# A change to a kernel

A Trainium2 kernel in raw Bass. Each change is traced through the code before it is run; then its result is given, and at the end why.

## The inputs

From the reference program:

~~~python
kernel_name = 'mk_xattn_ffn_d1_seqx_r4_2b3bef'
~~~

The reference program's inputs, by name, type and shape:

~~~text
x: float32 [8, 512, 512]
ctx_2048: float32 [8, 1601, 512]
L0_xattn_wq: float32 [512, 512]
L0_xattn_bq: float32 [512]
L0_xattn_wkv: float32 [1024, 512]
L0_xattn_bkv: float32 [1024]
L0_xattn_wp: float32 [512, 512]
L0_xattn_bp: float32 [512]
L0_ffn_w_gate: float32 [512, 8]
L0_ffn_wi_0: float32 [8, 512, 256]
L0_ffn_wi_1: float32 [8, 512, 256]
L0_ffn_wo: float32 [8, 256, 512]
~~~

## The kernel

This version passes the check below. Parts that the changes do not touch are left out, as marked.

~~~python
import itertools
from contextlib import ExitStack, contextmanager
import concourse.bass as bass
from concourse import mybir
F32 = mybir.dt.float32
F16 = mybir.dt.float16
BF16 = mybir.dt.bfloat16
I32 = mybir.dt.int32
U32 = mybir.dt.uint32
ALU = mybir.AluOpType
ACT = mybir.ActivationFunctionType
AX = mybir.AxisListType
P = 128
B, N, C = 8, 512, 512
M = 1601
H, DH = 16, 32
E, TOPK, FF = 8, 2, 256
CC = C // P
QT = N // P
HB = P // DH
NBLK = H // HB
KT = -(-M // P)
TAIL = M - (KT - 1) * P
VC = 2 * DH + 1
WSCALE = 64.0
EPS = 1e-5
ROUND = 12582912.0
QMAX = 127.0
@contextmanager
def phase(nc):
    with ExitStack() as held:
        sems = []
        def sem(name):
            sems.append(held.enter_context(nc.semaphore(name)))
            return sems[-1]
        with nc.Block() as block:
            yield block, sem
        for s in sems:
            nc.gpsimd.sem_clear(s)
        nc.all_engine_barrier()
class Steps:
    def __init__(self, eng, sem):
        self.eng, self.sem, self.n = eng, sem, 0
    def __call__(self, ins):
        self.n += 1
        ins.then_inc(self.sem, 1)
        self.eng.wait_ge(self.sem, self.n)
def sbuf(nc, held, name, shape, dt):
    return held.enter_context(nc.sbuf_tensor(name, shape, dt))
def banks(nc, held, names, dt=F32):
    n = 512 if dt == F32 else 1024
    return [held.enter_context(nc.psum_tensor(x, [P, n], dt)) for x in names]
def make_constants(nc, held):
    k = {
        "id32": sbuf(nc, held, "id32", [P, P], F32),
        "id16": sbuf(nc, held, "id16", [P, P], F16),
        "idb": sbuf(nc, held, "idb", [P, P], BF16),
        "ones": sbuf(nc, held, "ones", [P, P], F32),
    }
    with phase(nc) as (block, sem):
        filled, cut = sem("filled"), sem("cut")
        @block.gpsimd
        def _(pool):
            pool.memset(k["ones"][:, :], 1.0).then_inc(filled, 1)
            pool.wait_ge(filled, 1)
            pool.affine_select(out=k["id32"][:, :], in_=k["ones"][:, :], compare_op=ALU.is_equal, fill=0.0,
                               base=0, pattern=[[-1, P]], channel_multiplier=1).then_inc(cut, 1)
        @block.vector
        def _(dve):
            dve.wait_ge(cut, 1)
            dve.tensor_copy(k["id16"][:, :], k["id32"][:, :])
            dve.tensor_copy(k["idb"][:, :], k["id32"][:, :])
    return k
def inverse_std(dve, done, var, std, rstd, tmp):
    done(dve.reciprocal(rstd, std))
    done(dve.tensor_tensor(tmp, rstd, rstd, ALU.mult))
    done(dve.scalar_tensor_tensor(out=tmp, in0=var, scalar=EPS, in1=tmp, op0=ALU.add, op1=ALU.mult))
    done(dve.tensor_scalar(tmp, tmp, -0.5, 1.5, ALU.mult, ALU.add))
    done(dve.tensor_tensor(rstd, rstd, tmp, ALU.mult))
ROUNDS = 4
TERMS = 3
GROUP = 2
GROUPS = -(-KT // GROUP)
SLOTS = HB * GROUPS
UNITS = B * NBLK
LAST = UNITS * SLOTS
LAG = 3
NP = 4
KEY_CUTS = [0, 512, 896, 1280, M]
RANGE_TILES = [range(KEY_CUTS[r] // P, -(-KEY_CUTS[r + 1] // P)) for r in range(4)]
STACK_CUTS = [0, KEY_CUTS[3], M]
LATE_GROUP = KEY_CUTS[3] // (GROUP * P)
JOB_ORDER = [("k", 0), ("k", 1), ("v", 0), ("k", 2), ("v", 1), ("k", 3), ("v", 2), ("v", 3)]
FIRST_ORDER = [("k", 0), ("k", 1), ("k", 2), ("v", 0), ("v", 1), ("k", 3), ("v", 2), ("v", 3)]
FIRST_JOBS = [28, 31, 34, 37, 39, 43, 45, 47]
FIRST_QUERIES = [29, 36, 38, 40]
FIRST_CONTEXT = [10, 16, 26, 40]
NRAW = 4
BANKS = 3
SUM_LOW, SUM_HIGH = 0.5, float(2 ** 20)
OUT_HIGH = 1e30
TT = B * N // P
TILES = (B * N * TOPK + E * (P - 1)) // P
assert B * N * TOPK % P == 0
def group_tiles(g):
    return range(GROUP * g, min(GROUP * g + GROUP, KT))
def rows_of(kt):
    return P if kt < KT - 1 else TAIL
def steps_of(job):
    kind, _, r = job
    width = KEY_CUTS[r + 1] - KEY_CUTS[r] if kind == "k" else P
    return [width] * (TERMS * CC * (1 if kind == "k" else len(RANGE_TILES[r])))
OUT_SLOTS = dict(load=-6, bias=-2, round=0, ints=3, turn=6, stats=22)
OUT_SLOTS_END = dict(load=0, bias=4, round=0, ints=1, turn=2, stats=8)
NORM_SLOTS = dict(centre=0, high=1, low=2, xn_turn=7, xn_store=6)
NORM_SLOTS_END = dict(centre=0, high=1, low=2, xn_turn=3, xn_store=3)
QUANT_SLOTS = dict(q_round=0, q_ints=3, q_turn=6)
QUANT_SLOTS_FIRST = dict(q_round=0, q_ints=1, q_turn=2)
FOLLOWS = {
    "gate": dict(logits=1), "project": dict(y=1, x2=2, x2_store=8), "turn": dict(turned=1, project=4),
    "xn_turn": dict(xn_copy=1, gate=4), "q_turn": dict(q_turned=1), "q_project": dict(q_u=1, q_high=4, q_low=5, q_store=8),
    "wp_turn": dict(wp_copy=1), "wp_row": dict(wp_spread=1),
}
FOLLOWS_END = {
    "gate": dict(logits=1), "project": dict(y=1, x2=2, x2_store=3), "turn": dict(turned=1, project=2),
    "xn_turn": dict(xn_copy=1, gate=2), "q_turn": dict(q_turned=1), "q_project": dict(q_u=1, q_high=2, q_low=3, q_store=5),
    "wp_turn": dict(wp_copy=1), "wp_row": dict(wp_spread=1),
}
FIRST, END = -64, LAST + 48
class Plan:
    def __init__(self):
        self.table = {}
        for b in range(B):
            main = b > 0
            at = NBLK * (b - 1) * SLOTS if main else FIRST
            self.put("q_load", b, 0, at)
            self.put("q_aggregate", b, 0, at + (14 if main else 9))
            self.put("q_norm", b, 0, at + (15 if main else 9))
            self.put("q_scales", b, 0, at + (34 if main else 20))
            if main:
                self.put("sx_store", b, 0, at + 36)
                self.put("sx_load", b, 0, at + 43)
            for m in range(QT):
                self.put("q_stats", b, m, at + (6 + 2 * m if main else 6))
                self.put("q_centre", b, m, at + (24 + 2 * m if main else 13))
                self.put("q_amax", b, m, at + (27 + 2 * m if main else 18))
                for name, d in (QUANT_SLOTS if main else QUANT_SLOTS_FIRST).items():
                    self.put(name, b, m, at + d + (36 + 12 * m if main else 21 + m))
            for kb in range(NBLK):
                self.put("q_project", b, kb, at + (82 + 4 * kb if main else FIRST_QUERIES[kb]))
            at = NBLK * (b + 1) * SLOTS
            main = b + 1 < B
            self.put("scales", b, 0, at + (26 if main else 10))
            self.put("aggregate", b, 0, at + (88 if main else 29))
            self.put("norm", b, 0, at + (88 if main else 29))
            for m in range(QT):
                self.put("amax", b, m, at + (18 + 2 * m if main else 6 + m))
                for name, d in (OUT_SLOTS if main else OUT_SLOTS_END).items():
                    self.put(name, b, m, at + d + (28 + 12 * m if main else 11 + 3 * m))
                for name, d in (NORM_SLOTS if main else NORM_SLOTS_END).items():
                    self.put(name, b, m, at + d + (100 + 8 * m if main else 30 + 3 * m))
            for r in range(4):
                for c in range(CC):
                    at = (NBLK * b - 2) * SLOTS + 14 + 7 * r + (0, 2, 3, 5)[c] if b else FIRST + FIRST_CONTEXT[r]
                    self.put("context", b, CC * r + c, at)
                    self.put("context_load", b, CC * r + c, at - 6 if b else FIRST + (0, 4, 12, 42)[r])
        slices = {}
        self.end = {}
        for u in range(UNITS):
            new = [(kind, u, r) for kind, r in (JOB_ORDER if u else FIRST_ORDER)]
            if u == 0:
                for job in new:
                    at = FIRST + FIRST_JOBS[new.index(job)]
                    slices.setdefault(at, []).extend((job, m) for m in range(len(steps_of(job))))
                    self.end[job] = at
                continue
            at = (u - 1) * SLOTS
            load = [len(group_tiles(s % GROUPS)) for s in range(SLOTS)]
            total = sum(sum(steps_of(job)) for job in new)
            slot_end = [sum(load[:s + 1]) * total / sum(load) for s in range(SLOTS)]
            spent = 0
            for job in new:
                for m, step in enumerate(steps_of(job)):
                    spent += step
                    s = at + min(sum(e < spent - 0.5 for e in slot_end), SLOTS - 1)
                    slices.setdefault(s, []).append((job, m))
                self.end[job] = s
        for job, s in self.end.items():
            self.put(job[0] + "_ends", job[1], job[2], s + 1)
            if job[0] == "k" and job[2] >= 2:
                self.put("stack", job[1], job[2] - 2, s + 3)
        for v in range(UNITS):
            self.put("normalise", v, 0, (v + 1) * SLOTS + (16 if v % NBLK == 2 else 5))
            self.put("queries", v, 0, (v - 1) * SLOTS + 16 if v else FIRST + 35)
        for name, x in (("small", 5), ("wq_scale", 11), ("wq_ints", 19), ("wq_turn", 20), ("wq_copy", 27), ("sx_turn", 21),
                        ("sx_copy", 26), ("kv_high_k", 17), ("kv_low_k", 25), ("kv_high_v", 30), ("kv_low_v", 33),
                        ("wp_scale", 48), ("wp_ints", 50), ("wp_row", 50)):
            self.put(name, 0, 0, FIRST + x)
        for half in range(2):
            self.put("wp_turn", 0, half, FIRST + 52 + half)
        self.work, self.bank, self.turn, self.finish = {}, {}, {}, {}
        free_from, count = [FIRST] * BANKS, [0] * BANKS
        waiting, alone_until = [], FIRST
        def start(job, until):
            n = min(range(BANKS), key=lambda n: free_from[n])
            self.bank[job], self.turn[job] = n, count[n]
            count[n] += 1
            free_from[n] = until
        for s in range(FIRST, END):
            inside = 0 <= s < LAST
            for job, m in slices.get(s, []):
                if m == 0:
                    assert min(free_from) <= s, (job, s)
                    start(job, self.end[job] + (3 if inside else 2))
                self.work.setdefault(s, []).append((job, m))
                if m == len(steps_of(job)) - 1:
                    self.finish[job] = len(self.finish) + 1
            for kind in FOLLOWS:
                waiting += [(kind, b, m) for b, m in self.at(kind, s)]
            while waiting and min(free_from) <= s and (not inside or alone_until <= s):
                job = waiting.pop(0)
                start(job, s + (4 if inside else 2))
                alone_until = s + 4
                self.finish[job] = len(self.finish) + 1
                self.work.setdefault(s, []).append((job, None))
                for name, d in (FOLLOWS if inside else FOLLOWS_END)[job[0]].items():
                    self.put(name, job[1], job[2], s + d)
        assert not waiting
    def put(self, name, b, m, s):
        assert FIRST <= s < END, (name, b, m, s)
        self.table.setdefault((name, s), []).append((b, m))
    def at(self, name, s):
        return self.table.get((name, s), [])
def attention_pass(nc, k, t):
    plan = Plan()
    with phase(nc) as (block, sem):
        scores, shifted, lows, used = (sem("a_" + x) for x in ("scores", "exp", "lows", "used"))
        projected, highs = sem("a_projected"), sem("a_highs")
        free = [sem(f"a_free{n}") for n in range(BANKS)]
        keys_in = [[sem(f"a_keys_in{h}{n}") for n in range(2)] for h in range(2)]
        queries_in = [sem(f"a_queries_in{n}") for n in range(2)]
        ctx_in = [sem(f"a_ctx_in{n}") for n in range(NRAW)]
        ctx_high, ctx_split = sem("a_ctx_high"), sem("a_ctx_split")
        out_copied, inverted, out_step, out_ready, dve_step = (
            sem("a_" + x) for x in ("out_copied", "inverted", "out_step", "out_ready", "dve_step"))
        x_in = [sem(f"a_x_in{n}") for n in range(2)]
        measured, q_measured, padded = sem("a_measured"), sem("a_q_measured"), sem("a_padded")
        rounded, o_ints, biased, x2_ready, rooted, centred, xn_high, xn_low = (
            sem("a_" + x) for x in ("rounded", "o_ints", "biased", "x2_ready", "rooted", "centred", "xn_high", "xn_low"))
        x2_out = [sem(f"a_x2_out{m}") for m in range(QT)]
        xn_out = [sem(f"a_xn_out{n}") for n in range(2)]
        q_in, q_rooted, q_centred, q_scaled, q_rounded, q_ints, q_high, q_low, sx_out, sx_in = (
            sem("a_" + x) for x in ("q_in", "q_rooted", "q_centred", "q_scaled", "q_rounded", "q_ints", "q_high",
                                    "q_low", "sx_out", "sx_in"))
        q_out = [sem(f"a_q_out{n}") for n in range(2)]
        scaled = sem("a_scaled")
        first_split = sem("a_first_split")
        first_in, first_keys = [sem(f"a_first_in{n}") for n in range(CC)], sem("a_first_keys")
        biases_in, rows_in, biases, gate_high, kv_in, kv_high, kv_low = (
            sem("a_" + x) for x in ("biases_in", "rows_in", "biases", "gate_high", "kv_in", "kv_high", "kv_low"))
        wq_in, wq_rounded, wq_ints, wq_turned, wq_copied, wp_in, wp_rounded, wp_ints, sx_cut, sx_turned, sx_made = (
            sem("a_" + x) for x in ("wq_in", "wq_rounded", "wq_ints", "wq_turned", "wq_copied", "wp_in", "wp_rounded",
                                    "wp_ints", "sx_cut", "sx_turned", "sx_made"))
        kv_raw = t["p"]
        wq_raw, wp_raw = t["o_full"]
        sx_diag, wp_diag = (t["x_in"][n][:, :].rearrange("p (t n) -> p t n", t=QT) for n in range(2))
        w_q = [[t["p_low"][2 * n + half][:, :].bitcast(BF16).rearrange("p (t c) -> p t c", t=2) for half in range(2)]
               for n in range(2)]
        wq_ps = t["ps_s"][0][:, :].bitcast(BF16).rearrange("p (c o) -> p c o", c=CC)
        def high_of(kind, u, r):
            return 8 * u + (JOB_ORDER if u else FIRST_ORDER).index((kind, r)) + 1
        def wait_matmuls(eng, job):
            eng.wait_ge(projected, plan.finish[job])
        def wait_freed(eng, job):
            eng.wait_ge(free[plan.bank[job]], plan.turn[job] + 1)
        def freed(job):
            return free[plan.bank[job]]
        def bank(job):
            return t["ps_p"][plan.bank[job]]
        def token_rows(a, b, m):
            return a[(b * QT + m) * P:(b * QT + m + 1) * P, :]
        def wait_split(eng, count):
            if count <= CC:
                eng.wait_ge(first_split, count)
            else:
                eng.wait_ge(ctx_split, count - CC)
        def load_context(eng, b, n, landed):
            p = b * 4 * CC + n
            r, c = n // CC, n % CC
            a, e = KEY_CUTS[r], KEY_CUTS[r + 1]
            if p >= NRAW:
                wait_split(eng, p - NRAW + 1)
            eng.dma_start(t["ctx_raw"][p % NRAW][:, 0:e - a],
                          t["ctx_t"][b, c * P:(c + 1) * P, a:e]).then_inc(landed[p % NRAW], 16)
        def stack_keys(eng, u, h, heads, landed):
            wait_freed(eng, ("k", u, 2 + h))
            a, e = STACK_CUTS[h], STACK_CUTS[h + 1]
            for j in heads:
                for s in range(TERMS):
                    eng.dma_start(t["k_stack"][u % 2][s * DH:(s + 1) * DH, j, a:e],
                                  t["k_parts"][j * DH:(j + 1) * DH, s % 2, a:e]).then_inc(landed, 16)
        def wait_keys(eng, u, h):
            by_pool = TERMS * HB // 2 if u % 2 == 0 and h == 0 else 0
            eng.wait_ge(keys_in[h][u % 2], 16 * (TERMS * HB * (u // 2 + 1) - by_pool))
            if u == 0 and h == 0:
                eng.wait_ge(first_keys, 16 * by_pool)
        def context_low(eng, b, n):
            r, c = n // CC, n % CC
            a, e = KEY_CUTS[r], KEY_CUTS[r + 1]
            p = b * 4 * CC + n
            eng.wait_ge(ctx_high, p + 1)
            eng.tensor_tensor(t["ctx"][:, 1, c, a:e], t["ctx_raw"][p % NRAW][:, 0:e - a], t["ctx"][:, 0, c, a:e],
                              ALU.subtract).then_inc(ctx_split if p >= CC else first_split, 1)
        @block.sync
        def _(sp):
            def load_queries(v):
                sp.wait_ge(q_out[v % 2], 32 * (v // 2 + 1))
                if v >= 2:
                    sp.wait_ge(scores, SLOTS * (v - 1))
                b, kb = v // NBLK, v % NBLK
                for s in range(TERMS):
                    sp.dma_start(t["q_stack"][v % 2][s * DH:(s + 1) * DH, :, :],
                                 t["q_t"][1 if s == 2 else 0, kb, :, b * N:(b + 1) * N]
                                 .rearrange("(j d) n -> d j n", d=DH)).then_inc(queries_in[v % 2], 16)
            for s in range(FIRST, END):
                for b, _ in plan.at("q_load", s):
                    if b >= 1:
                        for n in range(2):
                            sp.wait_ge(q_out[n], 32 * (NBLK // 2) * b)
                    sp.dma_start(t["xm"][:, :, :],
                                 t["x"][b * N:(b + 1) * N, :].rearrange("(t p) c -> p t c", p=P)).then_inc(q_in, 16)
                    if b == 0:
                        sp.dma_start(wq_raw[:, :, :], t["wq"].rearrange("(t p) c -> p t c", p=P)).then_inc(wq_in, 16)
                        for part in range(2):
                            for c in range(CC):
                                sp.dma_start(kv_raw[c][:, part * C:(part + 1) * C],
                                             t["wkv_t"][c * P:(c + 1) * P, part * C:(part + 1) * C]).then_inc(kv_in, 16)
                for u, h in plan.at("stack", s):
                    stack_keys(sp, u, h, range(HB) if u or h else range(HB // 2), keys_in[h][u % 2])
                for v, _ in plan.at("queries", s):
                    load_queries(v)
                for b, n in plan.at("context_load", s):
                    if b or n >= CC:
                        load_context(sp, b, n, ctx_in)
                    if b == 0 and n == 2 * CC - 1:
                        sp.dma_start(wp_raw[:, :, :], t["wp"].rearrange("(t p) c -> p t c", p=P)).then_inc(wp_in, 16)
                for b, _ in plan.at("sx_store", s):
                    sp.wait_ge(q_scaled, 2 * b + 1)
                    with nc.allow_non_contiguous_dma(reason="one scale for each token"):
                        sp.dma_start(t["sx"][b * N:(b + 1) * N].rearrange("(t p) -> p t", p=P),
                                     t["q_scale"][:, :]).then_inc(sx_out, 16)
                for b, _ in plan.at("sx_load", s):
                    sp.wait_ge(sx_out, 16 * b)
                    wait_freed(sp, ("q_project", b - 1, NBLK - 1))
                    sp.dma_start(t["sx_row"][:, :],
                                 t["sx"][b * N:(b + 1) * N][None, :].to_broadcast([P, N])).then_inc(sx_in, 16)
                for b, kb in plan.at("q_store", s):
                    i = b * NBLK + kb
                    sp.wait_ge(q_low, i + 1)
                    sp.dma_start(t["q_t"][:, kb, :, b * N:(b + 1) * N].rearrange("s p n -> p s n"),
                                 t["q_parts"][i % 2][:, :, :]).then_inc(q_out[i % 2], 16)
                    sp.dma_start(t["q_full"][kb, :, b * N:(b + 1) * N], t["xm"][:, kb, :]).then_inc(q_out[i % 2], 16)
                for b, m in plan.at("load", s):
                    i = b * QT + m
# ... lines 365 to 380 left out
        def _(pe):
            def do_scores(s):
                v, j, g = s // SLOTS, s % SLOTS // GROUPS, s % GROUPS
                if s >= 2:
                    pe.wait_ge(shifted, s - 1)
                if s % SLOTS == 0:
                    wait_keys(pe, v, 0)
                    pe.wait_ge(queries_in[v % 2], 16 * TERMS * (v // 2 + 1))
                if s % SLOTS == LATE_GROUP:
                    wait_keys(pe, v, 1)
                for n, kt in enumerate(group_tiles(g)):
# ... lines 392 to 396 left out
            def begin(job):
                if plan.turn[job] >= 1:
                    pe.wait_ge(freed(job), plan.turn[job])
            def project_keys(job, m):
                _, u, r = job
                c, term = m // TERMS, m % TERMS
                w_part, x_part = (0, 0, 1)[term], (0, 1, 0)[term]
                c0, a, e = u % NBLK * P, KEY_CUTS[r], KEY_CUTS[r + 1]
                if m == 0:
                    begin(job)
                    if u == 0 and r == 0:
                        pe.wait_ge(kv_low, CC)
                    wait_split(pe, CC * (4 * (u // NBLK) + r + 1))
                mm = pe.matmul(bank(job)[:, 0:e - a], t["wkv"][:, w_part, c, c0:c0 + P], t["ctx"][:, x_part, c, a:e],
                               start=(m == 0), stop=(m == TERMS * CC - 1))
                if m == TERMS * CC - 1:
                    mm.then_inc(projected, 1)
            def project_values(job, m):
                _, u, r = job
                n, m = m // (TERMS * CC), m % (TERMS * CC)
                kt = RANGE_TILES[r][n]
                c0 = C + u % NBLK * P
                c, term = m // TERMS, m % TERMS
                w_part, x_part = (0, 0, 1)[term], (0, 1, 0)[term]
# ... lines 421 to 430 left out
            def turn_outputs(job):
                _, b, m = job
                begin(job)
                pe.wait_ge(o_ints, b * QT + m + 1)
                ps = bank(job)[:, :].bitcast(BF16)
                for c in range(CC):
                    mm = pe.transpose(ps[:, c * P:(c + 1) * P], t["oq"][:, c * P:(c + 1) * P], k["idb"][:, :])
                mm.then_inc(projected, 1)
            def project_outputs(job):
                _, b, m = job
                begin(job)
                wait_freed(pe, ("turn", b, m))
                for c in range(CC):
                    mm = pe.matmul(bank(job)[:, :], t["oq_t"][:, c, :], t["wp_t"][:, c, :], start=(c == 0),
                                   stop=(c == CC - 1))
                mm.then_inc(projected, 1)
            def turn_normed(job):
                _, b, m = job
                i = b * QT + m
                begin(job)
                pe.wait_ge(xn_low, i + 1)
                ps = bank(job)[:, :].bitcast(F16)
                for part in range(2):
                    for c in range(CC):
                        at = (part * CC + c) * P
                        mm = pe.transpose(ps[:, at:at + P], t["xn_parts"][i % 2][:, part, c * P:(c + 1) * P],
                                          k["id16"][:, :])
                mm.then_inc(projected, 1)
            def project_gate(job):
                _, b, m = job
                begin(job)
                wait_freed(pe, ("xn_turn", b, m))
                for part in range(2):
                    for c in range(CC):
                        mm = pe.matmul(bank(job)[:, 0:2 * E], t["xn_t"][(b * QT + m) % 2][:, part, c, :], t["gate"][:, c, :],
                                       start=(part == 0 and c == 0), stop=(part == 1 and c == CC - 1))
                mm.then_inc(projected, 1)
            def turn_queries(job):
                _, b, m = job
                begin(job)
                pe.wait_ge(q_ints, b * QT + m + 1)
                ps = bank(job)[:, :].bitcast(BF16)
                for c in range(CC):
                    mm = pe.transpose(ps[:, c * P:(c + 1) * P], t["xq"][:, c * P:(c + 1) * P], k["idb"][:, :])
                mm.then_inc(projected, 1)
            def project_queries(job):
                _, b, kb = job
                begin(job)
                if b == 0 and kb == 0:
                    pe.wait_ge(wq_copied, 1)
                wait_freed(pe, ("q_turn", b, QT - 1))
                for c in range(CC):
                    mm = pe.matmul(bank(job)[:, :], t["wq_t"][:, c, kb * P:(kb + 1) * P], t["xq_t"][:, c, :],
                                   start=(c == 0), stop=(c == CC - 1))
                mm.then_inc(projected, 1)
            def do_values(s):
                v, j, g = s // SLOTS, s % SLOTS // GROUPS, s % GROUPS
                head = s // GROUPS
                pe.wait_ge(lows, s + 1)
# ... lines 490 to 504 left out
            def turn_wp(job):
                _, _, half = job
                begin(job)
                pe.wait_ge(wp_ints, 2)
                ps = bank(job)[:, :].bitcast(BF16)
                for c in range(2):
                    for n in range(CC):
                        mm = pe.transpose(ps[:, c * C + n * P:c * C + (n + 1) * P],
                                          w_q[1][n // 2][:, n % 2, (2 * half + c) * P:(2 * half + c + 1) * P],
                                          k["idb"][:, :])
                mm.then_inc(projected, 1)
            def spread_wp(job):
                begin(job)
                pe.wait_ge(wp_rounded, 1)
                for n in range(CC):
                    mm = pe.matmul(bank(job)[:, n * P:(n + 1) * P], k["ones"][:, :], wp_diag[:, n, :], start=True,
                                   stop=True)
                mm.then_inc(projected, 1)
            for s in range(FIRST, END):
                if 0 <= s < LAST:
                    do_scores(s)
# ... lines 526 to 562 left out
        def _(act):
            def exponentials(s):
                g = s % GROUPS
                tiles = group_tiles(g)
                r = rows_of(tiles[-1])
                act.wait_ge(scores, s + 1)
                if s == 0:
                    act.wait_ge(kv_low, 2 * CC)
                if s >= NP:
                    act.wait_ge(used, s - NP + 1)
                act.activation(t["p"][s % NP][0:r, 0:len(tiles) * N], t["ps_s"][s % 2][0:r, 0:len(tiles) * N],
                               ACT.Exp, scale=float(DH) ** -0.5 / WSCALE).then_inc(shifted, 1)
            def keys_high(u, r):
                a, e = KEY_CUTS[r], KEY_CUTS[r + 1]
                wait_matmuls(act, ("k", u, r))
                if u == 0 and r == 0:
                    act.wait_ge(biases, 1)
                if u >= 1 and r == 0:
                    wait_keys(act, u - 1, 0)
                if u >= 1 and r == 3:
                    wait_keys(act, u - 1, 1)
                act.activation(t["k_parts"][:, 0, a:e], bank(("k", u, r))[:, 0:e - a], ACT.Identity,
                               bias=t["bk"][:, u % NBLK:u % NBLK + 1]).then_inc(highs, 1)
            def values_high(u, r):
                tiles = RANGE_TILES[r]
                wait_matmuls(act, ("v", u, r))
                if u >= 2 and r == 0:
                    act.wait_ge(used, SLOTS * (u - 1))
                act.copy(t["v"][u % 2][:, tiles[0]:tiles[-1] + 1, :, :].rearrange("p t h c -> p (t h) c")[:, :, 0:DH],
                         bank(("v", u, r))[:, 0:len(tiles) * P].rearrange("p (t d) -> p t d", d=DH)).then_inc(highs, 1)
            def copy_out(head):
                v, j = head // HB, head % HB
                act.wait_ge(used, GROUPS * (head + 1))
                if j == 0 and v >= 2:
                    act.wait_ge(out_ready, v - 1)
                act.copy(t["o_sums"][v % 2][:, j, :, :],
                         t["ps_o"][:, 0:QT * VC].rearrange("p (q c) -> p q c", q=QT)).then_inc(out_copied, 1)
            def context_high(b, n):
                p = b * 4 * CC + n
                r, c = n // CC, n % CC
                a, e = KEY_CUTS[r], KEY_CUTS[r + 1]
                if p < CC:
                    act.wait_ge(first_in[p], 16)
                else:
                    act.wait_ge(ctx_in[p % NRAW], 16 * (p // NRAW))
                if b >= 1 and c == 0:
                    wait_matmuls(act, ("v", NBLK * b - 1, r))
                act.copy(t["ctx"][:, 0, c, a:e], t["ctx_raw"][p % NRAW][:, 0:e - a]).then_inc(ctx_high, 1)
            def split_high(part):
                for c in range(CC):
                    act.wait_ge(kv_in, 16 * (part * CC + c + 1))
                    act.mul(t["wkv"][:, 0, c, part * C:(part + 1) * C], kv_raw[c][:, part * C:(part + 1) * C],
                            WSCALE).then_inc(kv_high, 1)
            def weight_ints(n, raw, rounded, ints):
                act.wait_ge(rounded, 1)
                for half in range(2):
                    act.activation(w_q[n][half][:, :, :], raw[:, 2 * half:2 * half + 2, :], ACT.Identity,
                                   bias=t["unround"][:, 0:1]).then_inc(ints, 1)
# ... lines 621 to 625 left out
            act.dma_start(t["bp_row"][:, :], t["bp"][None, :].to_broadcast([P, C])).then_inc(rows_in, 16)
            for s in range(FIRST, END):
                for _ in plan.at("kv_high_k", s):
                    split_high(0)
# ... lines 630 to 660 left out
                for b, m in plan.at("q_turned", s):
                    job = ("q_turn", b, m)
                    wait_matmuls(act, job)
                    if b >= 1 and m == 0:
                        wait_matmuls(act, ("q_project", b - 1, NBLK - 1))
                    act.copy(t["xq_t"][:, :, m * P:(m + 1) * P],
                             bank(job)[:, :].bitcast(BF16)[:, 0:C].rearrange("p (c n) -> p c n", c=CC)).then_inc(freed(job), 1)
                for b, kb in plan.at("q_high", s):
                    i = b * NBLK + kb
                    wait_freed(act, ("q_project", b, kb))
                    if i >= 2:
                        act.wait_ge(q_out[i % 2], 32 * (i // 2))
# ... lines 673 to 715 left out
        def _(dve):
            done = Steps(dve, dve_step)
            def low_probabilities(s):
                g = s % GROUPS
                tiles = group_tiles(g)
                r, n = rows_of(tiles[-1]), len(tiles) * N
                dve.wait_ge(shifted, s + 1)
                full = t["p"][s % NP][0:r, 0:n]
                high = full.bitcast(BF16).rearrange("p (n two) -> p n two", two=2)[:, :, 1]
                dve.tensor_tensor(t["p_low"][s % NP][0:r, 0:n], full, high, ALU.subtract).then_inc(lows, 1)
            def keys_low(u, r):
                job = ("k", u, r)
                a, e = KEY_CUTS[r], KEY_CUTS[r + 1]
                dve.wait_ge(highs, high_of("k", u, r))
                dve.scalar_tensor_tensor(out=t["k_parts"][:, 1, a:e], in0=bank(job)[:, 0:e - a],
                                         scalar=t["bk"][:, u % NBLK:u % NBLK + 1], in1=t["k_parts"][:, 0, a:e],
                                         op0=ALU.add, op1=ALU.subtract).then_inc(freed(job), 1)
            def values_low(u, r):
                job = ("v", u, r)
                tiles = RANGE_TILES[r]
                v = t["v"][u % 2][:, tiles[0]:tiles[-1] + 1, :, :].rearrange("p t h c -> p (t h) c")
                dve.wait_ge(highs, high_of("v", u, r))
                dve.tensor_tensor(v[:, :, DH:2 * DH],
                                  bank(job)[:, 0:len(tiles) * P].rearrange("p (t d) -> p t d", d=DH),
                                  v[:, :, 0:DH], ALU.subtract).then_inc(freed(job), 1)
            def invert(v):
                dve.wait_ge(out_copied, HB * (v + 1))
                dve.reciprocal(t["o_inv"][:, v, :, :], t["o_sums"][v % 2][:, :, :, 2 * DH]).then_inc(inverted, 1)
            def guess_inverse(var, v, rstd):
                done(dve.tensor_scalar(v, var, EPS, None, ALU.add))
                return dve.tensor_scalar(rstd.bitcast(I32), v.bitcast(I32), -0.5, float(0x5F3759DF), ALU.mult, ALU.add)
# ... lines 747 to 769 left out
            def split_low(part):
                for c in range(CC):
                    a, e = part * C, (part + 1) * C
                    dve.wait_ge(kv_high, part * CC + c + 1)
                    dve.scalar_tensor_tensor(out=t["wkv"][:, 1, c, a:e], in0=kv_raw[c][:, a:e], scalar=WSCALE,
                                             in1=t["wkv"][:, 0, c, a:e], op0=ALU.mult,
                                             op1=ALU.subtract).then_inc(kv_low, 1)
            dve.memset(k["eps"][:, :], EPS)
            for s in range(FIRST, END):
                for _ in plan.at("small", s):
                    dve.wait_ge(biases_in, 32)
# ... lines 781 to 816 left out
                for u, r in plan.at("v_ends", s):
                    values_low(u, r)
                if s > LAG + 2 and (s - LAG - 2) % SLOTS == 0 and s <= LAST + LAG + 2:
                    invert((s - LAG - 2) // SLOTS - 1)
                for b, n in plan.at("context", s):
                    if b == 0 and n < CC:
# ... lines 823 to 858 left out
                for b, kb in plan.at("q_u", s):
                    job = ("q_project", b, kb)
                    wait_matmuls(dve, job)
                    if b >= 1:
# ... lines 863 to 865 left out
                for b, kb in plan.at("q_low", s):
                    i = b * NBLK + kb
                    dve.wait_ge(q_high, i + 1)
                    dve.scalar_tensor_tensor(out=t["q_parts"][i % 2][:, 1, :], in0=t["xm"][:, kb, :],
                                             scalar=t["bq"][:, kb:kb + 1], in1=t["q_parts"][i % 2][:, 0, :],
                                             op0=ALU.add, op1=ALU.subtract).then_inc(q_low, 1)
                for b, m in plan.at("amax", s):
                    dve.wait_ge(out_ready, NBLK * (b + 1))
                    done(dve.tensor_reduce(t["o_amax"][:, m:m + 1], t["o_full"][b % 2][:, m, :], AX.X, ALU.max,
                                           apply_absolute_value=True))
# ... lines 876 to 912 left out
        def _(pool):
            out_done = Steps(pool, out_step)
            def normalise(v):
                b, kb = v // NBLK, v % NBLK
                sums, out = t["o_sums"][v % 2], t["o_full"][b % 2][:, :, kb * P:(kb + 1) * P]
                heads = out.rearrange("p q (j d) -> p j q d", d=DH)
# ... lines 919 to 927 left out
            def inverse_std(v, rstd):
                r = t["rstd_tmp"][:, :]
                for n in range(3):
                    out_done(pool.tensor_tensor(r, rstd, rstd, ALU.mult))
                    out_done(pool.tensor_tensor(r, r, v, ALU.mult))
                    out_done(pool.tensor_scalar(r, r, -0.5, 1.5, ALU.mult, ALU.add))
                    last = pool.tensor_tensor(rstd, rstd, r, ALU.mult)
                    if n < 2:
                        out_done(last)
                return last
            for s in range(FIRST, END):
                if s == 0:
                    pool.wait_ge(rows_in, 48)
# ... lines 941 to 976 left out
def attention(nc, k, t):
    with ExitStack() as held:
# ... lines 979 to 1004 left out
        t["ps_s"] = [held.enter_context(nc.psum_tensor(f"ps_s{n}", [P, GROUP * N], F32)) for n in range(2)]
# ... lines 1006 to 1032 left out
        def _(pe):
            pe.wait_ge(ready, 1)
            pe.matmul(ps[0:1, 0:1], fit[:, :], k["ones"][:, 0:1], start=True, stop=True).then_inc(summed, 1)
def attention_with_maximum(nc, k, t):
    ROUNDS = [range(0, 8), range(8, KT)]
    with ExitStack() as held:
# ... lines 1039 to 1051 left out
        ps_s = held.enter_context(nc.psum_tensor("g_ps_s", [P, 2048], F32))
        ps_t = held.enter_context(nc.psum_tensor("g_ps_t", [P, 1024], F32))
        ps_p, ps_o = banks(nc, held, ["g_ps_p", "g_ps_o"])
        with nc.Fori(0, B) as b, nc.Fori(0, NBLK) as kb, phase(nc) as (block, sem):
# ... lines 1056 to 1060 left out
            STEPS = [(j, n) for j in range(HB) for n in range(QT)]
# ... lines 1062 to 1119 left out
            def _(act):
                for i in range(len(STEPS)):
                    act.wait_ge(topped, i + 1)
                    if i > 0:
                        act.wait_ge(turned, 2 * i)
                        act.wait_ge(normed, i)
                    act.activation(prob[:, :], ps_s[:, 0:M], ACT.Exp, bias=top[:, 0:1], scale=scale,
                                   accum_out=total[:, 0:1]).then_inc(raised, 1)
# ... lines 1128 to 1193 left out
                def load(n):
                    if n >= 2:
                        sp.wait_ge(quantized, n - 1)
                        sp.wait_ge(x2_ready, QT * (n - 1))
                    sp.dma_start(o[n % 2][:, :, :], rows(t["o"], n)).then_inc(o_in[n % 2], 16)
                    sp.dma_start(xin[n % 2][:, :, :], rows(t["x"], n)).then_inc(x_in[n % 2], 16)
# ... lines 1200 to 1214 left out
                def add_bias(n):
                    pool.wait_ge(x_in[n % 2], 16 * (n // 2 + 1))
                    pool.tensor_tensor(xin[n % 2][:, :, :], xin[n % 2][:, :, :],
                                       t["bp_row"][:, None, :].to_broadcast([P, QT, C]), ALU.add).then_inc(biased, 1)
# ... lines 1219 to 1235 left out
                def copy_integers(n):
                    for half in range(2):
                        act.wait_ge(turned, 2 * n + half + 1)
                        act.copy(oqt[:, 2 * half:2 * half + 2, :],
                                 ps_b[half][:, :].rearrange("p (c n) -> p c n", c=2)).then_inc(copied, 1)
# ... lines 1241 to 1266 left out
                def quantize(n):
                    dve.wait_ge(o_in[n % 2], 16 * (n // 2 + 1))
                    done(dve.tensor_reduce(amax[:, :], o[n % 2][:, :, :], AX.X, ALU.max, apply_absolute_value=True))
                    done(dve.tensor_scalar(so[n % 2][:, :], amax[:, :], 1.0 / QMAX, 1e-8, ALU.mult, ALU.max))
                    done(dve.reciprocal(inv[:, :], so[n % 2][:, :]))
                    for m in range(QT):
                        last = dve.tensor_scalar(oy[:, m, :], o[n % 2][:, m, :], inv[:, m:m + 1], QMAX, ALU.mult, ALU.min)
                    done(last)
                    done(dve.tensor_scalar(o[n % 2][:, :, :], oy[:, :, :], -QMAX, ROUND, ALU.max, ALU.add))
                    if n >= 2:
                        dve.wait_ge(turned, 2 * (n - 1))
                    dve.tensor_scalar(oq[n % 2][:, :, :], o[n % 2][:, :, :], ROUND, None, ALU.subtract).then_inc(quantized, 1)
                def read_logits(n):
                    dve.wait_ge(gated, n + 1)
                    dve.tensor_copy(pair[:, :, :],
                                    ps_g[:, 0:QT * 2 * E].rearrange("p (t e) -> p t e", t=QT)).then_inc(logits_in, 1)
                    dve.wait_ge(logits_in, n + 1)
                    done(dve.tensor_tensor(t["logits"][:, bass.ds(i * (ROUNDS * QT) + n * QT, QT), :], pair[:, :, 0:E],
                                           pair[:, :, E:2 * E], ALU.add))
# ... lines 1286 to 1358 left out
PIECES = 3
VALUES = 6
NOWHERE = 1 << 20
MB = FF // P
# ... lines 1363 to 1367 left out
        def weight_piece(e, n, part):
            return t["wi"][:, e, part, 2 * n:2 * n + 2, :] if n < 2 else t["wo"][:, e, part, :, :]
# ... lines 1370 to 1405 left out
        before = sb("before", [P, P])
# ... lines 1407 to 1414 left out
        def _(pool):
            pool.iota(experts_i[:, :], [[1, E]], base=0, channel_multiplier=0)
            pool.iota(tile_i[:, :], [[1, TILES]], base=0, channel_multiplier=0)
            pool.iota(lane_i[:, :, :], [[1, P]], base=0, channel_multiplier=0)
            pool.iota(number_i[:, :, :], [[1, TILES]], base=0, channel_multiplier=0)
            pool.iota(block_i[:, :], [[1, TT]], base=0, channel_multiplier=0)
            pool.iota(row_i[:, :], [[1, 1]], base=1, channel_multiplier=1)
            pool.affine_select(out=before[:, :], in_=k["ones"][:, :], compare_op=ALU.is_gt, fill=0.0, base=0,
                               pattern=[[1, P]], channel_multiplier=-1).then_inc(made, 1)
        @block.sync
        def _(sp):
            for e in range(E):
                for n in range(PIECES):
                    if e >= 1:
                        sp.wait_ge(split, PIECES * (e - 1) + n + 1)
                    for h in range(2):
                        if n < 2:
                            sp.dma_start(raw[n][:, :, h * FF:(h + 1) * FF],
                                         (t["wi_0"], t["wi_1"])[h][e, n * 2 * P:(n + 1) * 2 * P, :]
                                         .rearrange("(c p) f -> p c f", p=P)).then_inc(loaded[n], 16)
                        else:
                            sp.dma_start(raw[n][:, h, :], t["w_out"][e, h * P:(h + 1) * P, :]).then_inc(loaded[n], 16)
        @block.scalar
        def _(act):
            def high_pieces(experts):
                for e in experts:
                    for n in range(PIECES):
                        act.wait_ge(loaded[n], 32 * (e + 1))
                        act.mul(weight_piece(e, n, 0), raw[n][:, :, :], WSCALE).then_inc(high, 1)
# ... lines 1444 to 1455 left out
        def _(pe):
            pe.wait_ge(hot_ready, 1)
            flat = any_hot_b[:, :, :].rearrange("p t e -> p (t e)")
            pe.matmul(ps_before[:, 0:TT * E], before_b[:, :], flat, start=True, stop=True)
            pe.matmul(ps_total[:, 0:TT * E], ones_b[:, :], flat, start=True, stop=True).then_inc(summed, 1)
            for c in range(TOPK):
                pe.wait_ge(marked[c], 2)
                for n in range(TT):
                    last = pe.matmul(ps_table[:, 0:VALUES * TILES], lane_hot[c][:, n // 2, :, n % 2],
                                     marks[c][:, n // 2, :, :, n % 2].rearrange("p v q -> p (v q)"),
                                     start=(c == 0 and n == 0), stop=(c == TOPK - 1 and n == TT - 1))
            last.then_inc(listed, 1)
# ... lines 1468 to 1471 left out
            def low_pieces(count):
                flat = lambda a: a.rearrange("p a b -> p (a b)")
                for e, n in itertools.islice(pieces, count):
                    dve.wait_ge(high, PIECES * e + n + 1)
                    dve.scalar_tensor_tensor(out=flat(weight_piece(e, n, 1)), in0=flat(raw[n][:, :, :]),
                                             scalar=WSCALE, in1=flat(weight_piece(e, n, 0)), op0=ALU.mult,
                                             op1=ALU.subtract).then_inc(split, 1)
# ... lines 1479 to 1552 left out
            def over(a, count):
                return a.rearrange("p (h two) -> p h two", two=2)[:, :, None, :].to_broadcast([P, TT // 2, count, 2])
            def along(a, count):
                return a[:, None, :, :].to_broadcast([P, TT // 2, count, 2])
# ... lines 1557 to 1599 left out
NX = 6
NY = 4
NZ = 5
NR = 3
BEHIND = 6
ADDED = 4
# ... lines 1606 to 1631 left out
            def gather(n):
                if n >= NX:
                    pool.wait_ge(begun, n - NX + 1)
                pool.indirect_dma_start(
                    out=xs[n % NX][:, :], out_offset=None, in_=t["xr"][:, :],
                    in_offset=bass.IndirectOffsetOnAxis(ap=t["slots"][:, n:n + 1], axis=0)).then_inc(x_in[n % NX], 16)
            def gather_other(n):
                if n == 1:
                    pool.wait_ge(cleared, 1)
                if n >= NR:
                    pool.wait_ge(added, n - NR + 1)
                pool.wait_ge(y_out[(n - 1) % NY], 16 * ((n - 1) // NY + 1))
                pool.indirect_dma_start(
                    out=other[n % NR][:, :], out_offset=None, in_=t["ys"][0:n * P, :],
                    in_offset=bass.IndirectOffsetOnAxis(ap=t["partners"][:, n:n + 1], axis=0),
                    bounds_check=n * P - 1, oob_is_err=False).then_inc(other_in[n % NR], 16)
            def scatter(n):
                pool.wait_ge(added, n + 1)
                pool.indirect_dma_start(
                    out=t["out"][:, :], out_offset=bass.IndirectOffsetOnAxis(ap=t["targets"][:, n:n + 1], axis=0),
                    in_=z[n % NZ][:, :], in_offset=None,
                    bounds_check=B * N - 1, oob_is_err=False).then_inc(z_out[n % NZ], 16)
# ... lines 1654 to 1663 left out
        def _(sp):
            for n in range(TILES):
                sp.wait_ge(y_ready, n + 1)
                sp.dma_start(t["ys"][n * P:(n + 1) * P, :], y[n % NY][:, :]).then_inc(y_out[n % NY], 16)
            for n in range(NY):
                sp.wait_ge(y_out[n], 16 * len(range(n, TILES, NY)))
        @block.tensor
        def _(pe):
            def turn_x(n):
                pe.wait_ge(x_in[n % NX], 16 * (n // NX + 1))
                if n >= 2:
                    pe.wait_ge(x_copied, n - 1)
                parts_x = xs[n % NX][:, 0:C].bitcast(F16)
                for b in range(2 * CC):
                    last = pe.transpose(ps_x[n % 2][:, b * P:(b + 1) * P], parts_x[:, b * P:(b + 1) * P],
                                        k["id16"][:, :])
                last.then_inc(x_turned, 1)
            def hide(n, e):
                pe.wait_ge(x_copied, n + 1)
                if n >= 2:
                    pe.wait_ge(multiplied, n - 1)
                for m in range(TERMS * CC):
                    c, term = m // TERMS, m % TERMS
                    x_part, w_part = (0, 1, 0)[term], (0, 0, 1)[term]
                    last = pe.matmul(ps_h[n % 2][:, :], xt[n % 2][:, x_part, c, :],
                                     t["wi"][:, bass.ds(e, 1), w_part, c, :].rearrange("p a f -> p (a f)"),
                                     start=(m == 0), stop=(m == TERMS * CC - 1))
                last.then_inc(hidden, 1)
            def turn_inner(n):
                pe.wait_ge(split, n + 1)
                if n >= 2:
                    pe.wait_ge(i_copied, n - 1)
                for part in range(2):
                    for m in range(MB):
                        at = (part * MB + m) * P
                        last = pe.transpose(ps_i[n % 2][:, at:at + P], parts[n % 2][:, part, m * P:(m + 1) * P],
                                            k["id16"][:, :])
                last.then_inc(i_turned, 1)
            def produce(n, e):
                pe.wait_ge(i_copied, n + 1)
                if n >= 2:
                    pe.wait_ge(y_ready, n - 1)
                for m in range(TERMS * MB):
                    c, term = m // TERMS, m % TERMS
                    i_part, w_part = (0, 1, 0)[term], (0, 0, 1)[term]
                    last = pe.matmul(ps_y[n % 2][:, :], it[n % 2][:, i_part, c, :],
                                     t["wo"][:, bass.ds(e, 1), w_part, c, :].rearrange("p a f -> p (a f)"),
                                     start=(m == 0), stop=(m == TERMS * MB - 1))
                last.then_inc(produced, 1)
# ... lines 1713 to 1726 left out
            def finish(n):
                act.wait_ge(produced, n + 1)
                if n >= NY:
                    act.wait_ge(y_out[n % NY], 16 * (n // NY))
                    act.wait_ge(begun, n - NY + 1)
                act.activation(y[n % NY][:, :], ps_y[n % 2][:, :], ACT.Copy,
                               scale=t["slot_weight"][:, n:n + 1]).then_inc(y_ready, 1)
# ... lines 1734 to 1744 left out
            def copy_x(n):
                dve.wait_ge(x_turned, n + 1)
                if n >= 2:
                    dve.wait_ge(hidden, n - 1)
                dve.tensor_copy(xt[n % 2][:, :, :, :].rearrange("p s c n -> p (s c n)"), ps_x[n % 2][:, :]).then_inc(x_copied, 1)
            def copy_inner(n):
                dve.wait_ge(i_turned, n + 1)
                if n >= 2:
                    dve.wait_ge(produced, n - 1)
                dve.tensor_copy(it[n % 2][:, :, :, :].rearrange("p s m n -> p (s m n)"),
                                ps_i[n % 2][:, 0:2 * MB * P]).then_inc(i_copied, 1)
            def begin_sum(n):
                dve.wait_ge(y_ready, n + 1)
                if n >= NZ:
                    dve.wait_ge(z_out[n % NZ], 16 * (n // NZ))
                dve.tensor_tensor(z[n % NZ][:, :], y[n % NY][:, :], xs[n % NX][:, C:2 * C],
                                  ALU.add).then_inc(begun, 1)
            def add_other(n):
                dve.wait_ge(begun, n + 1)
                if n >= 1:
                    dve.wait_ge(other_in[n % NR], 16 * ((n - 1) // NR + 1))
                dve.tensor_tensor(z[n % NZ][:, :], z[n % NZ][:, :], other[n % NR][:, :], ALU.add).then_inc(added, 1)
# ... lines 1767 to 1787 left out
def program(nc, x, ctx_t, wq, bq, wkv_t, bkv, wp, bp, w_gate, wi_0, wi_1, w_out, out):
# ... lines 1789 to 1792 left out
    for name, shape, dt in (
        ("q_full", (NBLK, P, B * N), F32),
        ("q_t", (2, NBLK, P, B * N), F16),
        ("sx", (B * N,), F32),
        ("o", (B * N, C), F32),
        ("xr", (B * N, 2 * C), F32),
        ("ys", (TILES * P, C), F32),
    ):
        t[name] = nc.dram_tensor("d_" + name, shape, dt).ap()
    t["xn"], t["x2"] = t["xr"][:, 0:C], t["xr"][:, C:2 * C]
    with ExitStack() as held:
# ... lines 1804 to 1810 left out
        with ExitStack() as outputs:
# ... lines 1812 to 1815 left out
            with ExitStack() as early:
                t["wkv"] = sbuf(nc, early, "wkv", [P, 2, CC, 2 * C], F16)
                t["wq_t"] = sbuf(nc, early, "wq_t", [P, CC, C], BF16)
                t["bk"], t["bv_row"] = sbuf(nc, early, "bk", [P, NBLK], F32), sbuf(nc, early, "bv_row", [P, C], F32)
                t["sq"], t["bq"] = (sbuf(nc, early, n, [P, NBLK], F32) for n in ("sq", "bq"))
                attention(nc, k, t)
            judge_range(nc, k, t)
# ... lines 1823 to 1832 left out
def kernel(**inputs):
# ... lines 1834 to 1843 left out
    for name, axes in order:
        a = _np.ascontiguousarray(_np.transpose(_np.asarray(inputs[name]), axes))
        arrays[f"in_{name}_dram"] = a
        args.append(nc.dram_tensor(f"in_{name}_dram", a.shape, _mybir.dt.from_np(a.dtype), kind="ExternalInput").ap())
    args.append(nc.dram_tensor("out_0_dram", (B, N, C), F32, kind="ExternalOutput").ap())
# ... lines 1849 to 1852 left out
~~~

## The check

Each version is built for the chip and then run in the instruction-level simulator with its race detector on. The run must end, and the outputs must be finite and agree with the reference within bounds. A version can fail by a data race, a semaphore race, a deadlock, NaN or inf, wrong values, a read of memory that it has not written, or a refusal by the build. The simulator fills memory that was never written with NaN and refuses most reads of bytes that still belong to an earlier tile. The race detector takes semaphore waits and drains, with what follows from them, as order. Queue order serves between TensorE's matmuls and transposes, except in the row-tile case below; on another engine it does not order a compute instruction's write after an earlier compute instruction's read, whatever the distance. It also counts as data races, when nothing orders them, two engines on one PSUM bank and 32-partition quadrant, reads included; two matmuls from different row tiles of one tiling mode into one bank and quadrant; and two Pool instructions in which different Q7 cores both read or both write the same 16 partitions, the cores being counted from each operand's start partition. A wait on an engine's compute instruction covers its earlier compute instructions. Most reads of SBUF or PSUM bytes last written under another tensor's name are refused, padding included.

## Change 1, to the kernel above

~~~diff
--- before.py
+++ after.py
@@ -147,7 +147,7 @@
                 for name, d in (QUANT_SLOTS if main else QUANT_SLOTS_FIRST).items():
                     self.put(name, b, m, at + d + (36 + 12 * m if main else 21 + m))
             for kb in range(NBLK):
-                self.put("q_project", b, kb, at + (82 + 4 * kb if main else FIRST_QUERIES[kb]))
+                self.put("q_project", b, kb, at + (82 + 6 * kb if main else FIRST_QUERIES[kb]))
             at = NBLK * (b + 1) * SLOTS
             main = b + 1 < B
             self.put("scales", b, 0, at + (26 if main else 10))
@@ -161,7 +161,7 @@
                     self.put(name, b, m, at + d + (100 + 8 * m if main else 30 + 3 * m))
             for r in range(4):
                 for c in range(CC):
-                    at = (NBLK * b - 2) * SLOTS + 14 + 7 * r + (0, 2, 3, 5)[c] if b else FIRST + FIRST_CONTEXT[r]
+                    at = (NBLK * b - 2) * SLOTS + (12, 19, 25, 31)[r] + (0, 2, 3, 5)[c] if b else FIRST + FIRST_CONTEXT[r]
                     self.put("context", b, CC * r + c, at)
                     self.put("context_load", b, CC * r + c, at - 6 if b else FIRST + (0, 4, 12, 42)[r])
         slices = {}
~~~

### Trace

1. Hunk 1 moves `q_project` for b ≥ 1 from `at + 82 + 4*kb` to `at + 82 + 6*kb`; it touches `ps_p` bank choice, `projected`, `free[]`, the followers `q_u`, `q_high`, `q_low`, `q_store`, and `q_out`. Hunk 2 moves `context` and `context_load` for b ≥ 1 from offsets 14, 21, 28, 35 to 12, 19, 25, 31; it touches `ctx_raw`, `ctx`, `ctx_in`, `ctx_high`, `ctx_split`. No instruction, operand or wait is added or removed.

2. Constants: KT = 13, GROUPS = 7, SLOTS = 28, a batch spans 112 slots. The wait values on `projected` and `free[]` come from `plan.finish` and `plan.turn`, so they follow the new plan. The risks are a wait cycle, a lost implicit order, or a `Plan` assert.

3. Does `load_queries` wait on a store queued behind it on SP? With `at = 112(b-1)`, kb = 0..3 are offered at 82, 88, 94, 100; stores follow at start + 8, earliest 90, 96, 102, 108. `queries` for v = 4b+kb sits at `(v-1)*28+16`: 100, 128, 156, 184. Its wait `q_out[v % 2] >= 32*(v//2+1)` needs store v only. kb = 0 is unchanged, the rest have 32 slots or more. Closed.

4. Does the next `q_load`, at 112, wait on `q_out[n] >= 64*b` ahead of the kb = 3 store? It needs all four stores. In SP's loop `q_load` comes before `q_store` within a slot, so the kb = 3 store must lie at 111 or earlier, so its job must start by 103. It is offered at 100. Start needs `alone_until <= s` and a free bank.

5. Competing jobs, relative to the same base, for output batch b-2 (b ≥ 2): `turn` at 34, 46, 58, 70, each `project` 4 later, the last near 74 to 78. `q_turn` at 42, 54, 66, 78, so `alone_until` is 82 or slightly later. `xn_turn` at 107, 115, 123, 131 wraps to 3, 11, 19 of the next period. From 82 to 106 only `q_project` waits, six slots apart against a four-slot hold, so early delay drains by kb = 3.

6. Banks at 100, unit slots 84 to 111. Loads per group are 2,2,2,2,2,2,1, sum 52. Costs: k 6144, 4608, 4608, 3852; v 6144, 4608, 4608, 4608; total 39180, 753.46 per load unit. Cumulative ends in load units: 8.15, 14.27, 22.42, 28.54, 34.66, 39.77, 45.88, 52. These give end slots 4, 7, 11, 15, 18, 21, 24, 27, and banks free at 7, 10, 14, 18, 21, 24, 27, 30. Each job starts at or one after the previous end.

7. Run with `q_project` at local −2, 4, 10, 16. Local 4: previous v3 freed at 2, kb0's bank by then too; k0 holds until 7, k1 takes one, kb1 takes the third until 8. Local 7: v0 takes k0's bank until 14. Local 10: kb2 takes kb1's bank until 14. Local 11 or 12: k2 takes k1's bank, free from 10. Local 15: v1 takes a bank free from 14. Local 16: the other is free, kb3 starts at 100, held until 20. Local 18: k3 takes k2's bank, free at 18, `min(free_from) <= s` holds. Local 21: v2 finds 20. The store lies at 108, before 112, and the asserts hold.

8. Does `context_high` wait on PE work that waits back on ACT? Base is unit 4b−2; in unit 4b−1 local slots the copies start at −16, −9, −3, 3. That contradicts the wait `("v", NBLK*b-1, r)`, whose jobs end at 11, 18, 24, 27. The resolution: jobs of u are sliced at `(u-1)*SLOTS`, so those of 4b−1 run in the base unit itself. Copies start at 12, 19, 25, 31 against ends 11, 18, 24, 27; each comes after. Steps 6 and 7 are unaffected, all units after unit 0 having one shape.

9. PE at slot 11 waits in `do_scores` for `shifted >= s-1`, issued earlier on ACT, so no cycle with ACT at 12. The k job of range r precedes its v job on PE, so the `c == 0` wait covers both readers of `ctx`; `context_low` follows through `ctx_high`.

10. Order of n: slots 12,14,15,17; 19,21,22,24; 25,27,28,30; 31,33,34,36 rise strictly, so the counts keep their meaning. Load p at slot −6 waits for split p−4: n = 8 loads at 19, n = 4 splits at 19; n = 12 at 25, n = 8 at 25. SP merely blocks; a `stack` in a slot precedes `context_load`, and ACT's needs lie earlier. Readers use `wait_split`, and data only arrives sooner.

11. The `q_u` wait under `if b >= 1` and the Pool `context` loop are left out.

12. No fault follows from the printed lines. The riskiest access is the earlier overwrite of `ctx`, closed by `wait_matmuls(act, ("v", NBLK * b - 1, r))`; next is the kb = 3 store, three slots clear of `q_load`. The forecast is a pass.

Verdict before the run: it passes the check (chance of passing: 77 in 100).

### Result

The version passed the check.

## Why change 1 passed

A near version deadlocked:

~~~text
DeadlockException: Deadlock detected!
simulate(): machine quiescent with 6 timeline(s) still parked — deadlock:
  Core 0: SP waits for an instruction of its own.
  The program has branches, so an instruction said to be still to come may never run.
  Core 0: SP is stuck at I-334 (DMACopy, kernel.py:330): a_q_out1 (Sem158) is 96 and must be >= 128. SP I-336 (DMACopy, kernel.py:360) would add 16, but comes 1 instruction after this wait, on the same engine; 25 more instructions would add to it.
[cut]
~~~

From that version to this one:

~~~diff
--- before.py
+++ after.py
@@ -148,5 +148,5 @@
                     self.put(name, b, m, at + d + (36 + 12 * m if main else 21 + m))
             for kb in range(NBLK):
-                self.put("q_project", b, kb, at + (82 + 8 * kb if main else FIRST_QUERIES[kb]))
+                self.put("q_project", b, kb, at + (82 + 6 * kb if main else FIRST_QUERIES[kb]))
             at = NBLK * (b + 1) * SLOTS
             main = b + 1 < B
~~~

The weakest place is SP's own queue. Before `q_load` of batch b, SP runs `sp.wait_ge(q_out[n], 32 * (NBLK // 2) * b)`, and only SP's `q_store` DMAs raise `q_out`. `q_load` precedes `q_store` in SP's slot loop, so all four stores of a batch must be planned before the next `q_load`, 112 slots after the batch's base. This rule comes from the code.

`82 + 6 * kb` keeps it. Key and value jobs hold at most two of the three banks, and the `alone_until` set by kb = 2 at 94 runs out at 98, so kb = 3 starts as offered at 100. With `q_store=8` its store lies at 108. The original `82 + 4 * kb` gave 102.

The near version's `82 + 8 * kb` offers kb = 3 at 106, so its store lies at 114, behind the wait at 112. The message fits: at b = 2 the wait needs 128, and stores 1, 3 and 5 give 3 × 32 = 96 on `a_q_out1`. I-336 at line 360, the first DMA of store 7, stands behind I-334, the `q_load` DMA at line 330, on SP. The 26 remaining DMAs match I-336 plus 25.

The earlier `ctx` overwrite is ordered by `wait_matmuls(act, ("v", NBLK * b - 1, r))`, with copies at 12, 19, 25, 31 after ends at 11, 18, 24, 27. Neither version was run on a chip.

The trace in hindsight. Steps 4 and 7 decided it: step 4 set the bound (start by 103, store by 111) and step 7 placed kb = 3 at 100, its store at 108. Step 7's "Local 11 or 12" recounts to 11. Step 12 ranked the `ctx` overwrite above the store, while the near run broke at the store. Steps 9 and 10 rested on left-out lines: the bodies of the PE and ACT slot loops and the caller of `context_low`. Step 11's placing of that caller on Pool was a guess. The pass settles, for the simulator only, that these lines and the `q_u` waits form no cycle or race under the new plan.

To carry over. When a change shifts slots in a static plan, list each wait whose semaphore is raised by DMAs from the same queue. Check that the last producer, follow-on offset included, still lands in a slot before the wait, given the order inside a slot.
